# A change to a kernel

A Trainium2 kernel in raw Bass. Each change is traced through the code before it is run; then its result is given, and at the end why.

## The inputs

From the reference program:

~~~python
kernel_name = 'mk_prb_d1_jaxref_r4_de8ee5'
~~~

The reference program's inputs, by name, type and shape:

~~~text
L0_attn_X: float32 [8, 512, 256]
L0_attn_Wq: float32 [16, 256, 128]
L0_attn_bq: float32 [16, 128]
L0_attn_Wk: float32 [16, 256, 128]
L0_attn_bk: float32 [16, 128]
L0_attn_Wv: float32 [16, 256, 64]
L0_attn_bv: float32 [16, 64]
L0_attn_Wo: float32 [1024, 256]
L0_attn_bo: float32 [256]
L0_attn_gamma: float32 [256]
L0_attn_beta: float32 [256]
L0_attn_lam: float32 []
L0_ffn_switch_w: float32 [256, 8]
L0_ffn_switch_b: float32 [8]
L0_ffn_w1: float32 [8, 256, 1024]
L0_ffn_b1: float32 [8, 1024]
L0_ffn_w2: float32 [8, 1024, 256]
L0_ffn_b2: float32 [8, 256]
~~~

## The kernel

This version passes the check below. Parts that the changes do not touch are left out, as marked.

~~~python
from contextlib import ExitStack
import concourse.bass as bass
from concourse import mybir
F32 = mybir.dt.float32
F32R = mybir.dt.float32r
I32 = mybir.dt.int32
U32 = mybir.dt.uint32
ALU = mybir.AluOpType
ACT = mybir.ActivationFunctionType
AXX = mybir.AxisListType.X
P, LOG_P = 128, 7
B, S, E = 8, 512, 256
H, D = 16, 64
T = B * S
NT = T // P
KT = E // P
# ... lines 17 to 28 left out
QT = S // P
# ... lines 30 to 33 left out
C_ID, C_UP, C_T = 0, P, 2 * P
# ... lines 35 to 37 left out
SC = SLOTS // P
M_HIGH, M_UNIT = P, P + 48
M_PAIR = M_UNIT + NT
MARKS = M_PAIR + NE * PAIR_TILES
def width(n):
    return FS if n < PAIR_TILES else 1
MOMENT_STEPS, RECIPROCAL_STEP = 9, 5
def moments_first(nc, step, stats, mom):
    v = nc.vector
    mean, dif, ve, rec = (mom[:, k, :] for k in (0, 2, 3, 4))
    v.tensor_tensor(mean, stats[:, :, 1], stats[:, :, 4], ALU.add)
    v.tensor_tensor(dif, stats[:, :, 1], stats[:, :, 4], ALU.subtract)
    step(v.tensor_tensor(ve, stats[:, :, 2], stats[:, :, 5], ALU.add))
    v.tensor_scalar(mean, mean, 0.5, None, ALU.mult)
    v.tensor_scalar(dif, dif, 0.5, None, ALU.mult)
    step(v.tensor_scalar(ve, ve, 1.0 / E, EPS, ALU.mult, ALU.add))
    step(v.tensor_tensor(dif, dif, dif, ALU.mult))
    step(v.tensor_tensor(ve, ve, dif, ALU.add))
    step(v.reciprocal(rec, ve))
def moments_second(nc, dve, step, mom, s_root, roots):
    v = nc.vector
    rstd, dif, ve, root = (mom[:, k, :] for k in (1, 2, 3, 5))
    dve.wait_ge(s_root, roots)
    step(v.tensor_tensor(dif, root, root, ALU.mult))
    step(v.tensor_tensor(dif, dif, ve, ALU.mult))
    step(v.tensor_scalar(dif, dif, -0.5, 1.5, ALU.mult, ALU.add))
    step(v.tensor_tensor(rstd, root, dif, ALU.mult))
GROUP = 2 * P
GROUPS = T // GROUP
# ... lines 67 to 72 stand in the diff
ROUTE_FROM = 452
ROUTE_OPS = (1,) * 8 + (0, 0, 2, 1) + (2,) * 8 + (1,) * 6 + (2,) * 2 + (1,) * 5
ONE_HOTS_FROM = 480
POOL_HOTS = 20
def front_stage(nc, ins, wp_d, xn_d, oW_d, oP_d, consts, slot_u, prob, tile_expert, token, ahead, s_ost):
    with ExitStack() as ctx:
        def sb(name, shape, dt=F32):
            return ctx.enter_context(nc.sbuf_tensor(name, shape, dt))
        def ps(name, shape):
            return ctx.enter_context(nc.psum_tensor(name, shape, F32))
        def sem(name):
            return ctx.enter_context(nc.semaphore(name))
        def then(first, second):
            with ExitStack() as early:
                was = [early.enter_context(nc.sbuf_tensor(*x)) for x in first]
            return was, [ctx.enter_context(nc.sbuf_tensor(*x)) for x in second]
        tne = [P, NT, NE]
        with ExitStack() as early:
            xl = [early.enter_context(nc.sbuf_tensor(f"xl{b}", [P, KT, S], F32R)) for b in (1, 0)][::-1]
            xn = early.enter_context(nc.sbuf_tensor("xn", [P, 2, S], F32))
        with ExitStack() as early:
            _, exr, oh, inc, exc, ones, col, den, line, column, column_u, high_hot, low_hot, marks, plan = (
                early.enter_context(nc.sbuf_tensor(name, shape, U32 if name == "column_u" else F32))
                for name, shape in (
                    ("xl_last", [P, KT, S]), ("ex_r", tne), ("oh", tne), ("inc", [P, NE, NT]), ("exc", [P, NE, NT]),
                    ("ones", [P, P]), ("col", [P, NT]), ("den", [P, NT]), ("line", [P, NT]), ("column", [P, NT]),
                    ("column_u", [P, NT]), ("high_hot", [P, NT, SC]), ("low_hot", [P, NT, P]),
                    ("marks", [P, MARKS]), ("plan", [P, 14 * NE])))
        sb("x_home", [P, 2, T])
# ... lines 102 to 134 left out
        p_tr, p_pv = ps("p_tr", [P, QT, P]), ps("p_pv", [P, S])
# ... lines 136 to 147 left out
        s_wvhi, s_wvlo = sem("w_vhi"), sem("w_vlo")
# ... lines 149 to 156 left out
        s_proj, s_hi, s_lo, s_vp, s_v = sem("a_proj"), sem("a_hi"), sem("a_lo"), sem("a_vp"), sem("a_v")
# ... lines 158 to 161 left out
        ident = consts[:, C_ID:C_ID + P]
# ... lines 163 to 189 left out
        def weights(j, part, what, u, k):
            o = (0 if what == "q" else KT * 2 * P) + k * 2 * P + u * P
            return w[j][:, part, o:o + P]
        def x_part(batch, part, k, a, b):
            if part == 0:
                return xh[batch % 2][:, k, a:b]
            return xl[batch % 2][:, k, a:b]
        def wv_of(pair, part, of=wv):
            return of[pair // 2 % 2][:, part, :, pair % 2 * P:(pair % 2 + 1) * P]
        def unit_of(pair):
            return (0, 1) if pair == 0 else (pair + 1,) if pair + 1 < NPAIRS else ()
        def with_logits(n):
            return n // 2 % QT == 0
        def v_banks(n):
            own = bank_of(n, "v")
            if n == 0:
                return [(p_tr[:, :, :].rearrange("p k s -> p (k s)"), 0), (p_pv[:, :], 0)]
            return [(own[:, :], 0), (p_pv[:, :], 0)] if with_logits(n) else [(own[:, :], 0), (own[:, :], 2 * P)]
        def raw_x(n):
            a = n % PER_BATCH * GROUP
            return xn[:, :, a:a + GROUP]
        def bank_of_x(n):
            return pX[min(n, PER_BATCH)]
        def group_at(pair):
            if pair % PAIRS in X_PAIRS and batch_of(pair) + 1 < B:
                return PER_BATCH * (batch_of(pair) + 1) + X_PAIRS.index(pair % PAIRS)
            return None
        def normed(n):
            return 2 * n + 2 - PER_BATCH if n >= PER_BATCH else n + 1
# ... lines 219 to 228 stand in the diff
                        queue.dma_start(qs[j][u][part * D:(part + 1) * D, m, :].bitcast(F32),
                                        a[:, part, :].bitcast(F32)).then_inc(s_dup[j][u], 16)
                else:
                    for half in range(2):
                        queue.dma_start(ks[j][u][half * D:(half + 1) * D, m, :, :].bitcast(F32),
                                        a[:, :, :].bitcast(F32)).then_inc(s_dup[j][u], 16)
        block = ctx.enter_context(nc.Block())
        @block.sync
        def _(sp):
            def load_x(n):
                if n >= PER_BATCH and n % PER_BATCH == 0:
                    sp.wait_ge(s_xst, 16 * n)
                    sp.wait_ge(s_xtr, n)
                sp.dma_start(raw_x(n), x_v[n]).then_inc(s_x[n], 16)
            def load_raw(pair):
                if pair >= 2:
                    sp.wait_ge(s_wqlo, 2 * (pair - 2) + 2)
                sp.dma_start(raw[pair % 2][:, :], ins["w_attn"][pair, :, 0:WQK]).then_inc(s_raw[pair % 2], 16)
            def load_raw_v(pair):
                if pair >= 4:
                    sp.wait_ge(s_vp, 2 * (pair // 2 - 2) + 2)
                    sp.wait_ge(s_wst[pair % 2], 32 * ((pair - 4) // 2 + 1))
                sp.dma_start(wv_of(pair, 1, wv_raw),
                             ins["w_attn"][pair, :, WQK:WPAIR].rearrange("p (k d) -> p k d", d=P)
                             ).then_inc(s_rawv[pair % 2], 16)
            def store_w(pair):
                j = pair % 2
                sp.wait_ge(s_wvlo, pair + 1)
                sp.dma_start(wp_d[pair, :, :, WQK:WPAIR].rearrange("p a (k d) -> p a k d", d=P),
# ... lines 258 to 268 left out
                sp.wait_ge(s_vp, 2 * (it - 2) + 2)
                for c in range(2):
                    if it < QT + 2:
                        sp.wait_ge(s_wst[c], 32 * (it - 1))
                    sp.dma_start(wv[a][:, :, :, c * P:(c + 1) * P].bitcast(F32),
                                 wp_d[(2 * it + c) % PAIRS, :, :, WQK:WPAIR].rearrange("p a (k d) -> p a k d", d=P)
                                 ).then_inc(s_wv[a], 16)
            def spread(u, what, pair):
                n = 4 * pair + 2 * u + (what == "k")
                sp.wait_ge(s_lo, n + 1)
                spread_by(sp, u, what, pair)
            def store_o(pair):
                batch = batch_of(pair)
                sp.wait_ge(s_o, pair + 1)
                h, a, b = pair % PAIRS, batch * S, (batch + 1) * S
                if whole(pair):
                    sp.dma_start(oW_d[h, :, a:b], oT_whole).then_inc(s_ost, 16)
                else:
                    sp.dma_start(oP_d[h - WHOLE, :, :, a:b], oT[:, :, :].bitcast(F32)).then_inc(s_ost, 16)
            load_x(0)
            load_x(1)
            sp.dma_start(consts[:, :], ins["consts"]).then_inc(s_const, 16)
            load_raw(0)
            sp.dma_start(bias[:, :, :], ins["attn_bias"]).then_inc(s_bias, 16)
            sp.dma_start(lam[:, :], ins["lam"]).then_inc(s_bias, 16)
            load_raw_v(0)
            load_raw(1)
            load_raw_v(1)
            sp.dma_start(sw[:, :, :], ins["sw"]).then_inc(s_sw, 16)
# ... lines 298 to 310 stand in the diff
                if pair == NPAIRS - PAIRS:
                    sp.wait_ge(s_proj, 4 * pair)
                    sp.wait_ge(s_vp, pair)
                    sp.wait_ge(s_xst, 16 * GROUPS)
                    sp.dma_start(marks[:, :], ins["marks"]).then_inc(s_marks, 16)
                if pair + 1 < NPAIRS:
                    for what in "qk":
                        spread(0, what, pair + 1)
                if pair >= 2:
                    store_o(pair - 2)
                if pair % 2 == 0 and QT <= pair // 2 + 2 < ITERS:
                    load_wv(pair // 2 + 2)
                if pair + 3 < PAIRS:
                    load_raw(pair + 3)
                if pair + 1 < NPAIRS:
                    spread(1, "q", pair + 1)
                if pair + 4 < PAIRS:
                    load_raw_v(pair + 4)
                if pair + 2 < PAIRS:
                    store_w(pair + 2)
                if pair + 1 < NPAIRS:
                    spread(1, "k", pair + 1)
                if PAIRS <= pair + 3 < NPAIRS:
                    load_w(pair + 3)
                if pair % PAIRS == X_PAIRS[1] + 1 and batch_of(pair) + 2 < B:
                    for n in range(PER_BATCH):
                        load_x(PER_BATCH * (batch_of(pair) + 2) + n)
            sp.wait_ge(s_route, 1)
            sp.wait_ge(s_proj, 4 * NPAIRS)
# ... lines 340 to 348 left out
        def _(pool):
            def low_v(pair):
                pool.wait_ge(s_wvhi, pair + 1)
                nc.gpsimd.tensor_tensor(wv_of(pair, 1), wv_of(pair, 1, wv_raw), wv_of(pair, 0).bitcast(F32),
                                        ALU.subtract).then_inc(s_wvlo, 1)
            def store_xn(n):
                if n < PER_BATCH:
                    pool.wait_ge(s_xn, normed(n))
                pool.wait_ge(s_xnd, normed(n))
                pool.dma_start(xn_v[n], raw_x(n)).then_inc(s_xst, 16)
            def low_qk(pair, half):
                pool.wait_ge(s_wqhi, 2 * pair + half + 1)
                j, a, b = pair % 2, half * HALF, (half + 1) * HALF
                nc.gpsimd.tensor_tensor(w[j][:, 1, a:b], raw[j][:, a:b], w[j][:, 0, a:b].bitcast(F32),
                                        ALU.subtract).then_inc(s_wqlo, 1)
            for e in range(NE):
                last_op = nc.gpsimd.memset(weight[:, e:e + 1], float(NE - e))
            last_op.then_inc(s_ones, 1)
            low_qk(0, 0)
            low_qk(0, 1)
            for n in range(PER_BATCH):
                store_xn(n)
            low_v(0)
            pool.wait_ge(s_swhi, 1)
            nc.gpsimd.tensor_tensor(wv[0][:, 1, :, 2 * P:WVC], sw[:, :, :], wv[0][:, 0, :, 2 * P:WVC].bitcast(F32),
                                    ALU.subtract).then_inc(s_swlo, 1)
            low_qk(1, 0)
            low_qk(1, 1)
            low_v(1)
            for g in range(STEPS):
                pair, st = g // TPP, g % TPP
                pool.wait_ge(s_rec, g + 1)
                e2 = ex[:, g % EX, 1, :]
# ... lines 382 to 388 stand in the diff
                if pair + 2 < PAIRS:
                    if st == 3:
                        low_qk(pair + 2, 0)
                    if st == 5:
                        low_qk(pair + 2, 1)
                if st == X_STEP and group_at(pair):
                    store_xn(group_at(pair))
                if g == ONES_STEP:
                    pool.wait_ge(s_proj, 4 * (pair + 1))
                    pool.wait_ge(s_xst, 16 * GROUPS)
                    nc.gpsimd.memset(ones[:, :], 1.0).then_inc(s_ones, 1)
                if 0 <= g - ONE_HOTS_FROM < POOL_HOTS:
                    if g == ONE_HOTS_FROM:
                        pool.wait_ge(s_slots, 1)
                        pool.wait_ge(s_marks, 16)
                    one_hot(nc.gpsimd, g - ONE_HOTS_FROM, s_hot)
                if g == STEPS - 4:
                    pool.wait_ge(s_token, 1)
                    pool.wait_ge(s_xst, 16 * GROUPS)
                    ahead.gather(pool, 0, 0)
                if g == STEPS - 3:
                    ahead.gather(pool, 0, 1)
            for s in range(FS):
                ahead.gather(pool, 1, s)
        @block.scalar
        def _(act):
            def high_v(pair):
                act.wait_ge(s_rawv[pair % 2], 16 * (pair // 2 + 1))
                nc.scalar.copy(wv_of(pair, 0), wv_of(pair, 1, wv_raw)).then_inc(s_wvhi, 1)
# ... lines 418 to 446 left out
                u, j = int(what[1]), pair % 2
                act.wait_ge(s_proj, n + 1)
                if pair >= 1:
                    act.wait_ge(s_dup[1 - j][u], 16 * DUPS * ((pair - 1) // 2 + 1))
                if n == 0:
                    act.wait_ge(s_bq, 1)
                b = bias[:, pair % PAIRS, bias_of[what[0]] + u:bias_of[what[0]] + u + 1]
                nc.scalar.activation(parts[what[0]][u][:, 0, :], bank_of(pair, what)[:, :],
                                     ACT.Identity, bias=b).then_inc(s_hi, 1)
            def copy_pT(g):
                pair, st = g // TPP, g % TPP
                act.wait_ge(s_tr, g + 1)
                if st == 0 and pair >= 2:
                    act.wait_ge(s_pv, pair - 1)
                qt = st % QT
                nc.scalar.copy(pT[pair % 2][st // QT][:, :, qt * P:(qt + 1) * P], p_tr[:, :, :]).then_inc(s_pT, 1)
            def copy_o(pair):
                act.wait_ge(s_pv, pair + 1)
                if pair >= 1:
                    act.wait_ge(s_ost, 16 * pair)
                if whole(pair):
                    nc.scalar.copy(oT_whole, p_pv[:, :]).then_inc(s_o, 1)
                else:
                    nc.scalar.copy(oT[:, 0, :], p_pv[:, :]).then_inc(s_ohi, 1)
            root()
            for n in range(PER_BATCH):
                normalise(n)
            scale_q(0)
            high_qk(0, 0)
# ... lines 476 to 494 stand in the diff
                    copy_o(pair - 2)
                what = AT_STEP.get(st - 1)
                if what and pair + 1 < NPAIRS:
                    high_part(pair + 1, what)
                if st == X_STEP + 1 and group_at(pair):
                    x_high(group_at(pair))
                if g >= LAG:
                    copy_pT(g - LAG)
                for m in range(2):
                    act.wait_ge(s_max, g + 1)
                    if m == 0 and g >= EX:
                        act.wait_ge(s_comb, g - EX + 1)
                    nc.scalar.activation(ex[:, g % EX, m, :], p_score[g % 2][:, m, :], ACT.Exp,
                                         bias=nmax[:, g % 2, m:m + 1],
                                         accum_out=rsum[:, g % 4, m:m + 1]).then_inc(s_exp, 1)
# ... lines 510 to 516 stand in the diff
                if pair + 2 < PAIRS:
                    if st == 1:
                        scale_q(pair + 2)
                    if st == 2:
                        high_qk(pair + 2, 0)
                    if st == 4:
                        high_qk(pair + 2, 1)
            def w1_high(n):
                act.wait_ge(ahead.landed["w1"][n], 16)
                for k in range(KT):
                    nc.scalar.copy(ahead.tiles["w1p"][n][:, 0, k, :], ahead.tiles["w1"][n][:, k, :]
                                   ).then_inc(ahead.s_w1hi, 1)
                    yield
            first, second = w1_high(0), w1_high(1)
            copy_pT(STEPS - 4)
            act.wait_ge(s_table, 1)
            act.wait_ge(s_route, 1)
            next(first)
            copy_pT(STEPS - 3)
            next(first)
            copy_o(NPAIRS - 2)
            copy_pT(STEPS - 2)
            act.wait_ge(ahead.s_tr, 1)
            nc.scalar.copy(ahead.xsp[0][:, 0, :, :], ahead.p_x[0][:, :, :]).then_inc(ahead.s_xhi, 1)
            copy_pT(STEPS - 1)
            next(second)
            next(second)
            nc.scalar.activation(ahead.warm[:, :], consts[:, 0:4], ACT.Gelu_apprx_tanh)
        @block.vector
        def _(dve):
# ... lines 547 to 626 left out
            def routing():
# ... lines 628 to 675 left out
                count = inc[:, :, NT - 1:NT]
                dve.wait_ge(s_marks, 16)
                eu, ep = [P, NE, NT], [P, NE, PAIR_TILES]
                step(vec.tensor_tensor(units_of, count.to_broadcast(eu),
# ... lines 680 to 685 left out
                step(vec.tensor_tensor(pairs_of, count.to_broadcast(ep),
# ... lines 687 to 772 left out
            def low_part(pair, what):
# ... lines 774 to 777 left out
                vec.scalar_tensor_tensor(out=parts[what[0]][u][:, 1, :], in0=bank_of(pair, what)[:, :], scalar=b,
                                         in1=parts[what[0]][u][:, 0, :].bitcast(F32),
                                         op0=ALU.add, op1=ALU.subtract).then_inc(s_lo, 1)
# ... lines 781 to 824 left out
            for g in range(STEPS):
# ... lines 826 to 864 left out
                for _ in range(ROUTE_OPS[g - ROUTE_FROM] if 0 <= g - ROUTE_FROM < len(ROUTE_OPS) else 0):
                    next(route_on)
            assert next(route_on, "over") == "over"
            for g in range(STEPS - 2, STEPS):
                reciprocals(g)
            combine(STEPS - 2)
            combine(STEPS - 1)
            def w1_low(n):
                for k in range(KT):
                    dve.wait_ge(ahead.s_w1hi, KT * n + k + 1)
                    w1p = ahead.tiles["w1p"][n]
                    vec.tensor_tensor(w1p[:, 1, k, :], ahead.tiles["w1"][n][:, k, :], w1p[:, 0, k, :].bitcast(F32),
                                      ALU.subtract).then_inc(ahead.s_w1lo, 1)
            w1_low(0)
            low_o(NPAIRS - 2)
            dve.wait_ge(ahead.s_xhi, 1)
            vec.tensor_tensor(ahead.xsp[0][:, 1, :, :], ahead.p_x[0][:, :, :], ahead.xsp[0][:, 0, :, :].bitcast(F32),
                              ALU.subtract).then_inc(ahead.s_xlo, 1)
            w1_low(1)
        @block.tensor
        def _(pe):
            def transpose_x(n):
                if n < PER_BATCH:
                    pe.wait_ge(s_xn, normed(n))
                else:
                    pe.wait_ge(s_o, group_pair(n) - 1)
                pe.wait_ge(s_xnd, normed(n))
                for k in range(KT):
                    for s in range(2):
                        last_op = nc.tensor.transpose(bank_of_x(n)[:, k, s * P:(s + 1) * P],
                                                      raw_x(n)[:, s, k * P:(k + 1) * P], ident)
# ... lines 896 to 901 stand in the diff
                pe.wait_ge(s_rd, ONEHOT)
                nc.tensor.matmul(pR, upper, oh[:, :, :], start=True, stop=True)
                nc.tensor.matmul(pC, ones[:, :], oh[:, :, :], start=True, stop=True).then_inc(s_rank, 1)
            def project(pair, what):
                n = 4 * pair + ORDER.index(what)
                j, u, batch = pair % 2, int(what[1]), batch_of(pair)
                bank = bank_of(pair, what)
                if what == "q0":
                    if pair >= 1:
                        pe.wait_ge(s_lo, 4 * pair - 1)
                    if pair == RANK_PAIR + 2:
                        pe.wait_ge(s_rd, ONEHOT + 3)
                    if pair < PAIRS:
                        pe.wait_ge(s_wqlo, 2 * pair + 1)
                    else:
                        pe.wait_ge(s_w[j], 16 * ((pair - PAIRS) // 2 + 1))
                    pe.wait_ge(s_xlo, PER_BATCH * (batch + 1))
                elif what == "k0":
                    if pair >= 1:
                        pe.wait_ge(s_lo, 4 * pair)
                    if pair < PAIRS:
                        pe.wait_ge(s_wqlo, 2 * pair + 2)
                elif what == "q1":
                    pe.wait_ge(s_lo, 4 * pair + 2)
                elif pair >= 1:
                    pe.wait_ge(s_v, pair + 1)
                else:
                    pe.wait_ge(s_lo, 1)
                for k in range(KT):
# ... lines 931 to 934 left out
            def values(n):
                it, half = n // 2, n % 2
                batch, columns = batch_of(2 * it), WVC if with_logits(n) else 2 * P
                if n >= 1:
                    pe.wait_ge(s_lo, 4 * n + 1)
# ... lines 940 to 969 left out
            def transposes(g):
# ... lines 971 to 975 left out
                for k in range(QT):
                    last_op = nc.tensor.transpose(p_tr[:, k, :], pm[:, g % 4, k * P:(k + 1) * P], ident)
# ... lines 978 to 985 left out
                    if pair >= 1:
                        pe.wait_ge(s_o, pair)
                    if group_at(pair + 1):
                        pe.wait_ge(s_xlo, group_at(pair + 1) + 1)
                for k in key_tiles:
                    for u in range(2):
                        c = j * P + u * D
                        last_op = nc.tensor.matmul(p_pv[u * D:(u + 1) * D, :], v[it % 2][:, k, c:c + D],
                                                   pT[j][u][:, k, :], start=(k == 0), stop=(k == QT - 1))
                if key_tiles[-1] == QT - 1:
                    last_op.then_inc(ahead.s_last_pv if pair == NPAIRS - 1 else s_pv, 1)
            def find_tokens(quarter):
                if quarter == 0:
                    pe.wait_ge(s_lo, 4 * NPAIRS)
                    pe.wait_ge(s_v, NPAIRS)
                    pe.wait_ge(s_hot, POOL_HOTS)
                    pe.wait_ge(s_hot_dve, NT - POOL_HOTS)
                for c in range(NT // 4 * quarter, NT // 4 * (quarter + 1)):
                    last_op = nc.tensor.matmul(p_token, low_hot_of(c), high_hot[:, c, :],
                                               start=(c == 0), stop=(c == NT - 1))
                if quarter == 3:
                    last_op.then_inc(s_table, 1)
            def first_transposes():
                pe.wait_ge(s_token, 1)
                pe.wait_ge(ahead.landed["xs"][0], 16 * FS)
                for k in range(KT):
                    for s in range(FS):
                        last_op = nc.tensor.transpose(ahead.p_x[0][:, k, s * P:(s + 1) * P],
# ... lines 1014 to 1021 stand in the diff
                pair, st = g // TPP, g % TPP
                scores(g)
                if g >= LAG:
                    transposes(g - LAG)
                if st == PV_FIRST and 1 <= pair < NPAIRS - 1:
                    times_v(pair - 1, (0, 1))
                if st == PV_LAST and pair >= 2:
                    times_v(pair - 2, (2, 3))
                if pair == NPAIRS - 1 and st in FIND_AT:
                    find_tokens(FIND_AT.index(st))
                if g == RANK_STEP:
                    ranks()
                if st in AT_STEP and pair + 1 < NPAIRS:
                    project(pair + 1, AT_STEP[st])
                if g == 1:
                    values(0)
                if st == V_STEP and pair + 1 < NPAIRS:
                    values(pair + 1)
                if st == X_STEP and group_at(pair):
                    transpose_x(group_at(pair))
            transposes(STEPS - 4)
            times_v(NPAIRS - 2, (0, 1))
            transposes(STEPS - 3)
            times_v(NPAIRS - 2, (2, 3))
            transposes(STEPS - 2)
            first_transposes()
            transposes(STEPS - 1)
            times_v(NPAIRS - 1, range(QT))
class Ahead:
    def __init__(self, nc, ins, xn_d, tile_expert, token, oT, warm, sem):
# ... lines 1052 to 1059 left out
        with ExitStack() as early:
            def two(name, shape, dt=F32):
                return [early.enter_context(nc.sbuf_tensor(f"{name}_{j}", shape, dt)) for j in range(2)]
# ... lines 1063 to 1068 left out
        with ExitStack() as early:
            for bank in range(6):
                early.enter_context(nc.psum_tensor(f"bank{bank}", [P, S], F32))
            self.p_x = [early.enter_context(nc.psum_tensor(f"p_x{j}", [P, KT, FFN_TILE], F32)) for j in range(2)]
# ... lines 1073 to 1086 left out
def ffn_and_output_stage(nc, ins, ys_d, oW_d, oP_d, consts, tile_expert, slot_u, prob, ahead, s_oT, out):
    with ExitStack() as ctx:
        def sb(name, shape, dt=F32):
            return ctx.enter_context(nc.sbuf_tensor(name, shape, dt))
        def ps(name, shape):
            return ctx.enter_context(nc.psum_tensor(name, shape, F32))
        def sem(name):
            return ctx.enter_context(nc.semaphore(name))
# ... lines 1095 to 1101 left out
        def then(first, second):
            with ExitStack() as early:
                was = [early.enter_context(nc.sbuf_tensor(*x)) for x in first]
            return was, [ctx.enter_context(nc.sbuf_tensor(*x)) for x in second]
# ... lines 1106 to 1152 left out
        ident = consts[:, C_ID:C_ID + P]
# ... lines 1154 to 1169 left out
        class Turn:
            def __init__(self, n, j, half, exact):
                self.n, self.j, self.half, self.exact = n, j, half, exact
                self.half_next = half + 1 if j == 1 else half
                self.half_before = half - 1 if j == 0 else half
                self.fs, self.fs_next, self.fs_before = (width(n + d) if exact else FS for d in (0, 1, -1))
            def after(self, k):
                return self.n >= k if self.exact else True
            def first(self):
                return self.exact and self.n == 0
            def x_in_middle(self):
                return self.exact and self.has(1) and (self.n == 0 or self.fs_next == 1)
            def second(self):
                return self.exact and self.n == 1
            def has(self, k):
                return self.n + k < FFN_TILES if self.exact else True
# ... lines 1186 to 1201 left out
        def _(sp):
            def body(t):
                n, j = t.n, t.j
                if t.has(2):
# ... lines 1206 to 1208 left out
                if t.has(1):
# ... lines 1210 to 1213 left out
                if t.has(2):
# ... lines 1215 to 1218 left out
                if t.has(1):
                    ahead.load(sp, 1 - j, "b2", e1)
                if t.exact and n == 1:
# ... lines 1222 to 1224 left out
            def store(n, j, fs):
                sp.wait_ge(s_yb, n + 1)
                if fs == 1:
# ... lines 1228 to 1231 left out
                                 ).then_inc(s_st[j], 16)
            x_v = ins["x"].rearrange("(n s p) e -> n p s e", s=2, p=P)
            out_v = out.rearrange("(n s p) e -> n p s e", s=2, p=P)
            oW_v = oW_d.rearrange("h p t -> p h t")
            oP_v = oP_d.rearrange("h p c t -> p c h t")
            def load_x(n):
                if n >= R:
                    sp.wait_ge(s_out, 2 * (n - R) + 2)
                sp.dma_start(x[n % R][:, :, :], x_v[n]).then_inc(s_x[n % R], 16)
            def load_whole(n):
                if n >= 2:
                    sp.wait_ge(s_ohi, n - 1)
                    sp.wait_ge(s_olo, n - 1)
                sp.dma_start(of[n % 2][:, :, :], oW_v[:, :, n * G:(n + 1) * G]).then_inc(s_of[n % 2], 16)
            def load_parts(n):
                op_free(sp, n)
                for c in range(2):
                    sp.dma_start(op[n % OPS][:, c, WHOLE:PAIRS, :].bitcast(F32), oP_v[:, c, :, n * G:(n + 1) * G]
                                 ).then_inc(s_op[n % OPS], 16)
            def first_of_output():
                sp.dma_start(wo[:, :, :], ins["wo"]).then_inc(s_wo, 16)
                sp.dma_start(rows[:, :, :], ins["out_rows"]).then_inc(s_rows_in, 16)
                sp.wait_ge(s_oT, 16 * B * PAIRS)
                for n in range(R):
                    load_x(n)
            def first_o():
                sp.wait_ge(s_w1lo, KT * FFN_TILES)
                load_whole(0)
# ... lines 1260 to 1267 stand in the diff
                sp.wait_ge(s_out, 2 * n + 2)
                sp.dma_start(out_v[n], acc[n % R][:, :, :]).then_inc(s_ost[n % R], 16)
            for n in range(GROUPS):
                if n + OPS < GROUPS:
                    load_whole(n + OPS)
                    load_parts(n + OPS)
                if n >= 2:
                    store_out(n - 2)
                    if n - 2 + R < GROUPS:
                        load_x(n - 2 + R)
            store_out(GROUPS - 2)
            store_out(GROUPS - 1)
            for r in range(R):
                sp.wait_ge(s_ost[r], 16 * (GROUPS // R))
            sp.wait_ge(s_st[0], 16 * (LOOPED // 2 + 1))
            sp.wait_ge(s_st[1], 16 * (LOOPED // 2))
        @block.gpsimd
        def _(pool):
            nc.gpsimd.memset(ones[:, :], 1.0).then_inc(s_ones, 1)
            nc.gpsimd.memset(bo_rows[:, :], 0.0).then_inc(s_ones, 1)
            def gather(n):
                pool.wait_ge(s_tr, n - 1)
                for s in range(width(n)):
                    ahead.gather(pool, n, s)
            for n in range(FFN_TILES):
                if n + 2 < FFN_TILES:
                    gather(n + 2)
                if n == 0:
# ... lines 1296 to 1325 left out
        def _(act):
            def x_high(n, j, fresh, fs):
# ... lines 1328 to 1330 left out
                nc.scalar.copy(xsp[j][:, 0, :, 0:fs * P], p_x[j][:, :, 0:fs * P]).then_inc(s_xhi, 1)
            def body(t):
# ... lines 1333 to 1336 left out
                for g in range(HG):
# ... lines 1338 to 1340 left out
                    for c in range(2):
                        f = 2 * g + c
                        nc.scalar.activation(h[:, g, c, 0:t.fs * P], p_h[g % 2][:, c, 0:t.fs * P], ACT.Gelu_apprx_tanh,
                                             bias=b1[j][:, f:f + 1]).then_inc(s_gelu, 1)
                    act.wait_ge(s_gelu, n * FT + 2 * g + 2)
                    nc.scalar.copy(hp[j][:, 0, 2 * g:2 * g + 2, 0:t.fs * P], h[:, g, :, 0:t.fs * P]).then_inc(s_hhi, 1)
                    if g == X_AT and t.x_in_middle():
                        x_high(n + 1, 1 - j, t.first(), t.fs_next)
                    if g == X_AT and not t.has(1):
                        act.wait_ge(s_w2[j], 16 * (t.half + 1))
                        nc.scalar.copy(w2p[j][:, 0, 0:HALF_F, :], w2[j][:, 0:HALF_F, :]).then_inc(s_w2hi, 1)
                if t.has(1) and not t.x_in_middle():
                    x_high(n + 1, 1 - j, not t.after(1), t.fs_next)
                if not t.has(1):
# ... lines 1355 to 1358 left out
                if t.exact and n == 1:
# ... lines 1360 to 1400 left out
        def _(dve):
            v = nc.vector
            def x_low(n, j, fs):
                dve.wait_ge(s_xhi, n + 1)
                v.tensor_tensor(xsp[j][:, 1, :, 0:fs * P], p_x[j][:, :, 0:fs * P],
                                xsp[j][:, 0, :, 0:fs * P].bitcast(F32), ALU.subtract).then_inc(s_xlo, 1)
            def w1_high(n, j, half, k, fresh):
                if k == 0:
                    dve.wait_ge(s_w1[j], 16 * (half + 1))
                    if not fresh:
                        dve.wait_ge(s_h, HG * (n - 1))
                v.tensor_copy(w1p[j][:, 0, k, :], w1[j][:, k, :]).then_inc(s_w1hi, 1)
            def w1_low(n, j, k):
                dve.wait_ge(s_w1hi, KT * n + k + 1)
                v.tensor_tensor(w1p[j][:, 1, k, :], w1[j][:, k, :], w1p[j][:, 0, k, :].bitcast(F32),
                                ALU.subtract).then_inc(s_w1lo, 1)
            def add_b2(n, j, half, fresh, fs):
                dve.wait_ge(s_y, n + 1)
                dve.wait_ge(s_b2[j], 16 * (half + 1))
                if not fresh:
                    dve.wait_ge(s_st[j], 16 * half)
                v.tensor_tensor(y[j][:, 0:fs, :], p_y[j][:, 0:fs, :],
                                b2[j][:, :].unsqueeze(1).to_broadcast([P, fs, E]), ALU.add).then_inc(s_yb, 1)
            def body(t):
                n, j = t.n, t.j
                if t.first():
                    dve.wait_ge(s_w2[0], 16)
                    v.tensor_copy(w2p[0][:, 0, :, :], w2[0][:, :, :]).then_inc(s_w2hi, 1)
                    dve.wait_ge(s_w2hi, 1)
                    v.tensor_tensor(w2p[0][:, 1, :, :], w2[0][:, :, :], w2p[0][:, 0, :, :].bitcast(F32), ALU.subtract
                                    ).then_inc(s_w2lo, 1)
                if t.second():
                    for k in range(KT):
# ... lines 1434 to 1439 stand in the diff
                        dve.wait_ge(s_y, n - 1)
                    v.tensor_tensor(hp[j][:, 1, 2 * g:2 * g + 2, 0:t.fs * P], h[:, g, :, 0:t.fs * P],
                                    hp[j][:, 0, 2 * g:2 * g + 2, 0:t.fs * P].bitcast(F32), ALU.subtract
                                    ).then_inc(s_hlo, 1)
# ... lines 1444 to 1452 stand in the diff
                if not t.has(1):
                    dve.wait_ge(s_w2hi_rest, 1)
                    v.tensor_tensor(w2p[j][:, 1, HALF_F:FT, :], w2[j][:, HALF_F:FT, :],
                                    w2p[j][:, 0, HALF_F:FT, :].bitcast(F32), ALU.subtract).then_inc(s_w2lo_dve, 1)
                if t.exact and n == 1:
                    dve.wait_ge(ahead.s_last_hi, 1)
                    v.tensor_tensor(ahead.oT[:, 1, :], ahead.p_last[:, :], ahead.oT[:, 0, :].bitcast(F32), ALU.subtract
                                    ).then_inc(ahead.s_last_lo, 1)
                if t.after(1):
                    add_b2(n - 1, 1 - j, t.half_before, not t.after(3), t.fs_before)
            assert HG == 2 * KT
            def output_weights(n):
                half = PAIRS // 2
                if n == WO_FROM:
                    dve.wait_ge(s_rows_in, 16)
                    v.tensor_scalar(rows[:, 1:3, :], rows[:, 1:3, :], OUT_SCALE, None, ALU.mult).then_inc(s_scaled, 1)
                    dve.wait_ge(s_wo, 16)
                    v.tensor_reduce(wo_mean[:, 0:half], wo[:, 0:half, :], AXX, ALU.add).then_inc(s_mean, 1)
                    v.tensor_reduce(bo_mean[:, :], rows[:, 0, :], AXX, ALU.add).then_inc(s_mean, 1)
                elif n == WO_FROM + 1:
                    v.tensor_reduce(wo_mean[:, half:PAIRS], wo[:, half:PAIRS, :], AXX, ALU.add).then_inc(s_mean, 1)
                    dve.wait_ge(s_mean, 3)
                    v.tensor_scalar(wo_mean[:, :], wo_mean[:, :], 1.0 / E, None, ALU.mult).then_inc(s_mean, 1)
                    v.tensor_scalar(bo_mean[:, :], bo_mean[:, :], 1.0 / E, None, ALU.mult).then_inc(s_mean, 1)
                    dve.wait_ge(s_mean, 5)
                    v.tensor_scalar(rows[:, 0, :], rows[:, 0, :], bo_mean[:, 0:1], None, ALU.subtract
                                    ).then_inc(s_centred, 1)
                elif n in (WO_FROM + 2, WO_FROM + 3):
                    a = half * (n - WO_FROM - 2)
# ... lines 1482 to 1559 left out
        def _(pe):
            def transposes(n, j, half, fresh, fs):
                pe.wait_ge(s_xs[j], 16 * FS * (half + 1) if fs == FS else 16 * (PAIR_TILES // 2 * (FS - 1) + half + 1))
                if not fresh:
                    pe.wait_ge(s_xlo, n - 1)
                for k in range(KT):
                    for s in range(fs):
                        last_op = nc.tensor.transpose(p_x[j][:, k, s * P:(s + 1) * P],
                                                      xs[j][s][:, k * P:(k + 1) * P], ident)
                last_op.then_inc(s_tr, 1)
            def hidden(t):
# ... lines 1571 to 1573 left out
                for g in range(HG):
                    if t.after(1) or g >= 2:
                        pe.wait_ge(s_gelu, (n * HG + g - 1) * 2)
                    for f in range(2 * g, 2 * g + 2):
                        for k in range(KT):
                            for c, (a, b) in enumerate(THREE):
                                last_op = nc.tensor.matmul(
                                    p_h[g % 2][:, f % 2, 0:t.fs * P], w1p[j][:, a, k, f * P:(f + 1) * P],
                                    xsp[j][:, b, k, 0:t.fs * P],
                                    start=(k == 0 and c == 0), stop=(k == KT - 1 and c == 2))
                    last_op.then_inc(s_h, 1)
                    if g == X_AT and t.x_in_middle():
                        transposes(n + 1, 1 - j, t.half_next, t.first(), t.fs_next)
            def outputs(n, j, fresh, fs, last=False):
# ... lines 1588 to 1591 left out
                for s in range(fs):
# ... lines 1593 to 1600 left out
            def body(t):
                hidden(t)
                if t.has(1) and not t.x_in_middle():
                    transposes(t.n + 1, 1 - t.j, t.half_next, not t.after(1), t.fs_next)
# ... lines 1605 to 1624 left out
def build(nc, ins, out):
# ... lines 1626 to 1630 left out
    with ExitStack() as ctx:
        def sb(name, shape, dt=F32):
            return ctx.enter_context(nc.sbuf_tensor(name, shape, dt))
# ... lines 1634 to 1689 left out
~~~

## The check

Each version is built for the chip and then run in the instruction-level simulator with its race detector on. The run must end, and the outputs must be finite and agree with the reference within bounds. A version can fail by a data race, a semaphore race, a deadlock, NaN or inf, wrong values, a read of memory that it has not written, or a refusal by the build. The simulator fills memory that was never written with NaN and refuses most reads of bytes that still belong to an earlier tile. The race detector takes semaphore waits and drains, with what follows from them, as order. Queue order serves between TensorE's matmuls and transposes, except in the row-tile case below; on another engine it does not order a compute instruction's write after an earlier compute instruction's read, whatever the distance. It also counts as data races, when nothing orders them, two engines on one PSUM bank and 32-partition quadrant, reads included; two matmuls from different row tiles of one tiling mode into one bank and quadrant; and two Pool instructions in which different Q7 cores both read or both write the same 16 partitions, the cores being counted from each operand's start partition. A wait on an engine's compute instruction covers its earlier compute instructions. Most reads of SBUF or PSUM bytes last written under another tensor's name are refused, padding included.

## Change 1, to the kernel above

~~~diff
--- before.py
+++ after.py
@@ -67,6 +67,7 @@
 PER_BATCH = S // GROUP
 X_PAIRS, X_STEP = (3, 5), 3
 MAGIC, NEWTON = 1597463007.0, 3
+WARM = (12, 8)
 LATER_STEPS = QT + 7 + 3 * NEWTON
 EX = 3
 WVC = 2 * P + NE
@@ -219,10 +220,10 @@
         x_v = ins["x"].rearrange("(n s p) e -> n p s e", s=2, p=P)
         xn_v = xn_d.rearrange("(n s p) e -> n p s e", s=2, p=P)
         HALF = KT * 2 * P
-        def spread_by(queue, u, what, pair):
+        def spread_by(queue, u, what, pair, maps=range(2)):
             j = pair % 2
             src = parts[what][u]
-            for m in range(2):
+            for m in maps:
                 a = src[m * D:(m + 1) * D]
                 if what == "q":
                     for part in range(2):
@@ -298,13 +299,17 @@
             sp.dma_start(swb[:, :], ins["swb"]).then_inc(s_bv, 16)
             sp.dma_start(bv[:, :], ins["bv"]).then_inc(s_bv, 16)
             spread(0, "q", 0)
+            sp.wait_ge(s_lo, 2)
+            spread_by(sp, 0, "k", 0, (1,))
+            sp.wait_ge(s_wvhi, 1)
+            load_raw_v(2)
+            load_raw(2)
             for what in "qk":
                 spread(1, what, 0)
+            sp.wait_ge(s_wvhi, 2)
+            load_raw_v(3)
             for n in range(PER_BATCH, 2 * PER_BATCH):
                 load_x(n)
-            load_raw(2)
-            for pair in (2, 3):
-                load_raw_v(pair)
             store_w(0)
             store_w(1)
             for pair in range(NPAIRS):
@@ -382,7 +387,7 @@
                 if g == 0:
                     pool.wait_ge(s_lam, 1)
                 nc.gpsimd.tensor_scalar(e2, e2, rrec[:, g % 4, 1:2], lam[:, 0:1], ALU.mult, ALU.mult).then_inc(s_e2, 1)
-                if g == 1:
+                if g == 4:
                     low_v(2)
                 if st == 6 and pair + 3 < PAIRS:
                     low_v(pair + 3)
@@ -476,19 +481,19 @@
             for n in range(PER_BATCH):
                 x_high(n)
             high_qk(0, 1)
+            high_v(0)
             high_part(0, "q0")
             high_part(0, "k0")
             act.wait_ge(s_lo, 2)
-            spread_by(act, 0, "k", 0)
-            high_v(0)
+            spread_by(act, 0, "k", 0, (0,))
             act.wait_ge(s_sw, 16)
             nc.scalar.copy(wv[0][:, 0, :, 2 * P:WVC], sw[:, :, :]).then_inc(s_swhi, 1)
             high_part(0, "q1")
             high_part(0, "k1")
+            high_v(1)
             scale_q(1)
             high_qk(1, 0)
             high_qk(1, 1)
-            high_v(1)
             for g in range(STEPS):
                 pair, st = g // TPP, g % TPP
                 if st == 2 and pair >= 2:
@@ -510,7 +515,7 @@
                 if g == EXP_STEP:
                     act.wait_ge(s_rd, SHIFTED)
                     nc.scalar.activation(exr[:, :, :], lg[:, :, :], ACT.Exp).then_inc(s_re, 1)
-                if g == 0:
+                if g == 3:
                     high_v(2)
                 if st == 5 and pair + 3 < PAIRS:
                     high_v(pair + 3)
@@ -896,6 +901,9 @@
                 last_op.then_inc(s_xtr, 1)
             def group_pair(n):
                 return PAIRS * (n // PER_BATCH - 1) + X_PAIRS[n % PER_BATCH]
+            def keep_warm(count):
+                for _ in range(count):
+                    nc.tensor.transpose(p_tr[:, 0, :], ident, ident)
             def ranks():
                 pe.wait_ge(s_ones, 2)
                 pe.wait_ge(s_lo, 4 * (RANK_PAIR + 1) + 3)
@@ -1014,8 +1022,10 @@
                                                       ahead.tiles["xs"][0][s][:, k * P:(k + 1) * P], ident)
                 last_op.then_inc(ahead.s_tr, 1)
             pe.wait_ge(s_const, 16)
+            keep_warm(WARM[0])
             for n in range(PER_BATCH):
                 transpose_x(n)
+            keep_warm(WARM[1])
             for what in ORDER:
                 project(0, what)
             for g in range(STEPS):
@@ -1260,8 +1270,8 @@
                 load_whole(1)
                 load_parts(0)
             turns(body, before_last=first_o)(sp)
+            load_parts(1)
             load_parts(2)
-            load_parts(1)
             load_whole(2)
             store(FFN_TILES - 1, 0, 1)
             def store_out(n):
@@ -1434,6 +1444,10 @@
                         w1_high(2, 0, 1, k, False)
                     for k in range(KT):
                         w1_low(2, 0, k)
+                early = t.has(1) and t.exact and t.fs == 1
+                if early:
+                    for k in range(KT):
+                        w1_high(n + 1, 1 - j, t.half_next, k, False)
                 for g in range(HG):
                     dve.wait_ge(s_hhi, n * HG + g + 1)
                     if g == 0 and t.after(2):
@@ -1444,9 +1458,9 @@
                     if g == X_AT and t.x_in_middle():
                         x_low(n + 1, 1 - j, t.fs_next)
                     if t.has(1) and not t.first() and not t.second():
-                        if g < KT:
+                        if g < KT and not early:
                             w1_high(n + 1, 1 - j, t.half_next, g, not t.after(1))
-                        else:
+                        if g >= KT:
                             w1_low(n + 1, 1 - j, g - KT)
                 if t.has(1) and not t.x_in_middle():
                     x_low(n + 1, 1 - j, t.fs_next)
~~~

### Trace

1. Hunks, in order.
   - `WARM = (12, 8)`: two counts.
   - `spread_by` gains `maps`. It touches `qs`/`ks` and `s_dup`.
   - SP prologue: half of the k spread of pair 0 comes here. `load_raw_v(2)`, `load_raw(2)` and `load_raw_v(3)` move up with waits on `s_wvhi`.
   - Pool: `low_v(2)` goes from g 1 to g 4.
   - ACT prologue: `high_v(0)` and `high_v(1)` move up, and ACT spreads map 0 only. `high_v(2)` goes from g 0 to g 3.
   - PE: `keep_warm` writes `p_tr[:, 0, :]`, 12 times before `transpose_x` and 8 times after.
   - Output stage SP: `load_parts(1)` comes before `load_parts(2)`.
   - FFN DVE: on exact tiles of width 1, both `w1_high` of the next tile precede the g loop.

2. Does the split k spread keep its count and order? Each map of k issues two DMAs (`for half in range(2)`). ACT issues m=0 and SP m=1, so four DMAs and 64 counts in all, as before. Destinations differ in `m`. The source holds the hi part by ACT and the lo part by DVE. SP has `sp.wait_ge(s_lo, 2)`, where k0 is instruction n=1, the same condition as `n + 1` in `spread`. `high_part` for pair 1 overwrites the source only after `act.wait_ge(s_dup[1 - j][u], 16 * DUPS * ...)`, which needs the halves of both queues. `range(2)` as a default can be iterated again. The split holds.

3. Can `load_raw_v(2)` run too early? `wv_of(2, 1, wv_raw)` is index 2//2%2 = 1, columns 0:128. Pairs 0 and 1 use index 0. The wait on `s_vp` for pair >= 4 suggests that the raw data shares bytes with `wv` part 1, so `low_v` works in place. Index 1 then has no earlier reader under that name. The allocation lines are left out, so an alias with something else cannot be examined.
   Semaphore: `high_v(0)` waits for `s_rawv[0]` >= 16. The second DMA on that semaphore is issued after `sp.wait_ge(s_wvhi, 1)`, that is, after `high_v(0)` passed its wait. Load 3 on `s_rawv[1]` follows `sp.wait_ge(s_wvhi, 2)` likewise. Different increments cannot meet either wait; each stream is now closed before its second transfer.

4. `load_raw(2)` writes `raw[0]` after `sp.wait_ge(s_wqlo, 2)`, so `low_qk(0, 0)` and `low_qk(0, 1)` are complete. These waited on `s_wqhi` 1 and 2, so ACT's reads are done as well. The wait on `s_raw[0]` >= 16 has passed by then. Clean.

5. Does the prologue run to the end?
   - ACT: `high_v(0)` needs `load_raw_v(0)`, issued before any of the new SP waits. Then come q0 and k0 with `s_proj` 1 and 2, then `s_lo` 2 from DVE.
   - SP: `s_lo` 1, `s_lo` 2, `s_wvhi` 1 (already given), `s_wqlo` 2 (Pool's first work), then `s_lo` 3 and 4 in `spread(1, ...)`.
   - ACT gives `s_hi` 3 and 4 without anything from SP beyond loads already issued: `sw` is issued before. PE's q1 waits for `s_lo` 2 and k1 for `s_lo` 1.
   - `high_v(1)` needs `s_rawv[1]` 16, issued earlier, and gives `s_wvhi` 2. SP then goes on to load 3 and the x loads, whose waits `s_xst` 32 and `s_xtr` 2 come from Pool and PE prologues.
   - Pool: `low_v(0)` needs `s_wvhi` 1, the sw part needs `s_swhi`, `low_v(1)` needs `s_wvhi` 2. All are ahead of the loop in ACT.

   No cycle is found.

6. Later V weights: ACT does `high_v(2)` at g=3 (count 3) and `high_v(3)` at g=5 (count 4). Pool does `low_v(2)` at g=4 after `s_wvhi` 3 and `low_v(3)` at g=6 after 4, so the index-to-count relation stands. `high_v(2)` waits for `s_rawv[0]` 32, whose load is in the SP prologue. `store_w(2)` in SP's pair 0 waits for `s_wvlo` 3. Before it in that trip SP waits for `s_lo` of pair 1, `s_wqlo` 4, `s_vp` 2 and `s_wst[0]` 32; of pair 2's V weights these need at most the load in the SP prologue. `values(2)`, the first matmul user of `wv[1]`, runs at `V_STEP` of pair 1. Count and progress agree.

7. Does moving ACT instructions remove order that another wait leant on? Pool's order low_v(0), sw, low_v(1) is unchanged, and `s_wvhi` 2 covers all earlier ACT compute instructions. `s_swhi` still follows its copy. The V copies write column ranges in `wv` that `scale_q`, `high_qk` and `high_part` do not name. Nothing is lost in the printed code.

8. `keep_warm`: the operands are `ident`, fp32 in SBUF, and the output is an fp32 PSUM slice of 128 columns, the form `transposes` uses. The first call comes after `pe.wait_ge(s_const, 16)`, so the bytes are loaded. No semaphore is touched. The first later writer of the bank is `values(0)` or a `transposes` call, both TensorE; the Trainium skill's tensor engine page says that matmuls start and complete in program order. Stale `has_written` bits: the value groups after it begin with their own flags in left-out lines, while a transpose is overwritten by later transposes.

9. Is another engine in p_tr's bank during the second eight? ACT `x_high` and DVE's low part read `bank_of_x(n)` = `pX[0]` and `pX[1]` at that time, unordered with PE. The PSUM skill page makes a write against a read of one bank and quadrant a collision. Thus the question is whether `pX[0]` or `pX[1]` is the bank of `p_tr`. `transpose_x` for n >= 2 waits on `s_o`, the copy out of `p_pv`, so `pX[2]` appears to be `p_pv`. The first two are defined in left-out lines. The separate index for n < 2 fits any bank idle in the prologue, projection or score banks included. Printed code shows no conflict; this point stays open.
   `copy_pT(0)` reads `p_tr` only after `s_tr` 1, behind all of the warm transposes.

10. Early `w1_high`: take an exact tile n with fs 1, calling `w1_high(n + 1, 1 - j, half_next, k, False)`. The k=0 call waits for `s_w1[1-j]` and `s_h` >= HG*n, so hidden(0..n-1) are done, including the last reader of `w1p[1-j]`. DVE's own earlier read of part 0 in `w1_low(n-1)` is covered too: hidden(n-1) cannot run before that data is low-split. The old `fresh` was `not t.after(1)`, False for such n, so the wait is the same. The loop skips `w1_high` under `not early`, and `if g >= KT` gives `w1_low` at g = 2, 3 with HG = 4: two increments of each semaphore per tile. n=0 and n=1 have width FS, so neither special case doubles up.

11. Can the earlier place deadlock? The wait now precedes only `s_hhi`, the `s_y` wait and the low split of g=0. hidden(n-1) precedes the n-tile's work on PE. The load of w1 for n+1 can start once `w1_low(n-1)` has freed the buffer. The SP lines of that load are left out, but a need for the g=0 low split of tile n would be unusual. No cycle is visible.

12. Swapped `load_parts`: each uses its own `op[n % OPS]` and `s_op[n % OPS]`, and each calls `op_free(sp, n)`. The loads of 0, 1, 2 before a loop that starts at `n + OPS` fit OPS = 3. The body of `op_free` is not printed, so whether slot 1 leant on a wait made for slot 2 cannot be seen. Both still come before `load_whole(2)` and the last store, so any wait in either was already owed there.

13. Weighing: every printed wait closes. The riskiest new access is the warm transposes into `p_tr` beside readers of `pX[0]` and `pX[1]`; toward the first real reader of `p_tr` it is closed by `act.wait_ge(s_tr, g + 1)`, while the bank identity is unseen. `op_free` is second. The forecast is a pass, with a PSUM bank race as the main alternative.

Verdict before the run: it passes the check (chance of passing: 77 in 100).

### Result

The version passed the check. It also gave the right result on a Trainium2 chip.

## Why change 1 passed

A near version failed with a semaphore race:

~~~text
SemaphoreRace: SP (I-72) increments semaphore 150:w_rawv0 from 16 to 32 and is not ordered after Activation (I-3011)'s wait for it >= 16, which can be met by SP (I-58) (incremented it to 16) and also by this update: on hardware the wait may pass after either.
~~~

From that version to this one:

~~~diff
--- before.py
+++ after.py
@@ -302,9 +302,11 @@
             sp.wait_ge(s_lo, 2)
             spread_by(sp, 0, "k", 0, (1,))
+            sp.wait_ge(s_wvhi, 1)
             load_raw_v(2)
             load_raw(2)
-            load_raw_v(3)
             for what in "qk":
                 spread(1, what, 0)
+            sp.wait_ge(s_wvhi, 2)
+            load_raw_v(3)
             for n in range(PER_BATCH, 2 * PER_BATCH):
                 load_x(n)
@@ -480,17 +482,17 @@
                 x_high(n)
             high_qk(0, 1)
+            high_v(0)
             high_part(0, "q0")
             high_part(0, "k0")
             act.wait_ge(s_lo, 2)
             spread_by(act, 0, "k", 0, (0,))
-            high_v(0)
             act.wait_ge(s_sw, 16)
             nc.scalar.copy(wv[0][:, 0, :, 2 * P:WVC], sw[:, :, :]).then_inc(s_swhi, 1)
             high_part(0, "q1")
             high_part(0, "k1")
+            high_v(1)
             scale_q(1)
             high_qk(1, 0)
             high_qk(1, 1)
-            high_v(1)
             for g in range(STEPS):
                 pair, st = g // TPP, g % TPP
~~~

The tightest spot is the V weight load for pairs 2 and 3. It was already in SP's prologue and now starts earlier there; it adds a second 16 to `s_rawv[0]` and `s_rawv[1]`. ACT's `high_v(0)` waits for `s_rawv[0]` >= 16, a value that a second load in flight can also help to reach. In this version `sp.wait_ge(s_wvhi, 1)` stands before `load_raw_v(2)`, and `s_wvhi` 1 is given by the copy behind that wait. `sp.wait_ge(s_wvhi, 2)` does the same before `load_raw_v(3)`.

The near version lacks both lines. Its message names `w_rawv0`, raised from 16 to 32 by SP (I-72), not ordered after the Activation wait for >= 16. Likely I-58 is `load_raw_v(0)`, I-72 is `load_raw_v(2)` and I-3011 is the wait in `high_v(0)`. The same gap for `s_rawv[1]` is not in the message.

The waits end, because `high_v(0)` and `high_v(1)` need only loads that SP issued before them, and nothing ahead of them in ACT's prologue needs what SP does after them. Placing `high_v(0)` before `high_part(0, "q0")` and `high_v(1)` before `scale_q(1)` gives the two counts earlier. The rule comes from the message. The skill's DMA page gives the chip's side: two DMAs in flight on one semaphore can satisfy a wait before the first has landed.

The trace in hindsight. Step 3 decided it: it closed both semaphores with `s_wvhi` 1 and 2; the near version's message shows that some such order was needed for `w_rawv0`. Step 5 showed that the added waits end.

Step 13 is wrong to take `copy_pT` as the first real reader of `p_tr`: `v_banks(0)` puts the first V values in that bank, `values(0)` writes them at g 1, and the first `transposes` call comes only at g = `LAG`. Whatever reads those values out comes first, in left-out lines; the warm transposes still precede `values(0)` in PE's order.

Step 3's in-place reading of `wv_raw`, step 9's bank of `pX[0]` and `pX[1]`, and step 12's `op_free` with OPS = 3 rested on left-out lines. Step 11 guessed at the w1 load. The pass settles for the checker that the warm transposes meet no reader in their bank, and that swapping `load_parts(1)` with `load_parts(2)` is harmless.

To carry over. When a DMA load that reuses a semaphore is moved earlier, check that its issue is ordered behind the increments that make up the previous count, or behind the wait for that count through a semaphore given after that wait, and that the engine giving it is not itself held up by the mover.
